# A change to a kernel

A Trainium2 kernel in raw Bass. Each change is traced through the code before it is run; then its result is given, and at the end why.

## The inputs

From the reference program:

~~~python
kernel_name = 'mk_gnn_preln_d2_gnn_r8_2e2e8d'
~~~

The reference program's inputs, by name, type and shape:

~~~text
x: float32 [6250, 160]
src: int32 [200000]
dst: int32 [200000]
edge_attr_3: float32 [200000, 3]
edge_attr_4: float32 [200000, 4]
edge_attr_64: float32 [200000, 64]
node_vec1: float32 [6250, 1]
L0_gnn_W_skip0: float32 [64, 96]
L0_gnn_W_skip1: float32 [32, 32]
L0_gnn_W_nl0: float32 [64, 64]
L0_gnn_W_nl1: float32 [32, 32]
L0_gnn_W_fc1: float32 [64, 64]
L0_gnn_W_fc2: float32 [64, 224]
L0_gnn_W_out_s: float32 [96, 96]
L0_gnn_W_out_v: float32 [128, 32]
L1_gnn_lin1_ws: float32 [64, 64]
L1_gnn_lin1_wv: float32 [32, 32]
L1_gnn_fc_w1: float32 [64, 64]
L1_gnn_fc_w2: float32 [64, 224]
L1_gnn_sc_ws: float32 [64, 96]
L1_gnn_sc_wv: float32 [32, 32]
L1_gnn_lin2_ws: float32 [96, 96]
L1_gnn_lin2_wv: float32 [128, 32]
~~~

## The kernel

This version passes the check below. Parts that the changes do not touch are left out, as marked.

~~~python
import numpy as np
import concourse.bass as bass
from concourse import mybir
from contextlib import ExitStack
FP32 = mybir.dt.float32
INT32 = mybir.dt.int32
ALU = mybir.AluOpType
ACT = mybir.ActivationFunctionType
AX = mybir.AxisListType
P = 125
NODES = 6250
EDGES = 200000
S_CH, V_CH = 64, 32
# ... lines 14 to 20 stand in the diff
WCOLS = 224
SIGNED = WCOLS + 32
MSG = 96 + 3 * 128
OUT = 96 + 3 * V_CH
FEATS = 352
ROW = 256
SUMS = 2 * 97
X_ROUNDS = ((4, 5), (6, 7), (0, 1), (2, 3))
NEAR = 64
QUARTER = 32
ACCS = 4
ACC_ROWS = NODES + 2 * P
LANES = 128
WINDOW = 128
ZERO_PARTS = 6
# ... lines 36 to 42 stand in the diff
         (1, 0, 32, 160, "out_v", 64), (1, 32, 96, 96, "out_v", 0), (1, 96, 128, 128, "out_v", 0),
         (2, 0, 32, 128, "out_v", 32), (2, 32, 96, 160, "out_v", 0), (2, 96, 128, 0, "out_s", 64),
         (3, 0, 32, 96, "out_v", 96), (3, 32, 64, 128, "out_v", 96), (3, 64, 96, 160, "out_v", 96))
WHOLE_COLS = ((128, 0, 160), (128, 96, 192), (128, 0, 192), (96, 96, 192))
TILE_MSG = 608
BLOCKS = TILE_MSG // 32
def bc(ap, axis, n):
    ap = ap.unsqueeze(axis)
    shape = list(ap.shape)
    shape[axis] = n
    return ap.to_broadcast(shape)
def due(n, least=1):
    return not isinstance(n, int) or n >= least
def loop(engine, first, end, body, peel=1):
    for i in range(first, first + peel):
        body(i)
    with engine.Fori(first + peel, end) as i:
        body(i)
def exists(i):
    return not isinstance(i, int) or i >= 0
class Phase:
    pass
def allocate(nc, ctx):
    k = Phase()
    def sb(name, shape, dt=FP32):
        return ctx.enter_context(nc.sbuf_tensor(name, shape, dt))
    k.zero = sb("zero", [128, ZERO_COLS])
    k.zeroed = [ctx.enter_context(nc.semaphore(f"zeroed{l}")) for l in (0, 1)]
    k.ident = sb("ident", [128, 128])
    k.falling = sb("falling", [P, 1])
# ... lines 73 to 79 stand in the diff
    k.near_i = sb("near_i", [128, GROUPS, 2], INT32)
    k.near_rows = sb("near_rows", [128, GROUPS])
    k.moved = sb("moved", [128, GROUPS])
# ... lines 83 to 90 stand in the diff
    k.out_s = [sb(f"out_s{l}", [96, 96]) for l in (0, 1)]
    k.out_v = [sb(f"out_v{l}", [128, V_CH]) for l in (0, 1)]
    k.map_q = [sb(f"map_q{l}", [128, 64]) for l in (0, 1)]
# ... lines 94 to 99 stand in the diff
    k.rhat = nc.dram_tensor("rhat", [P, GROUPS * G * 3], FP32).ap()
# ... lines 101 to 106 stand in the diff
def zero_past_nodes(engine, k, layer):
    rows = k.acc[layer][0][NODES:ACC_ROWS, :].rearrange("r c -> (r c)").rearrange("(p f) -> p f", p=128)
    engine.dma_start(rows, k.zero[:, 0:PAST_COLS]).then_inc(k.zeroed[layer], 16)
ZEROINGS = (ACCS - 1) * ZERO_PARTS + 1
def setup_phase(nc, k, w, ea3, attr, dst_col):
    ctx = ExitStack()
    with ctx:
        def sb(name, shape, dt=FP32):
            return ctx.enter_context(nc.sbuf_tensor(name, shape, dt))
        def sem(name):
            return ctx.enter_context(nc.semaphore(name))
# ... lines 118 to 124 left out
        PART = GROUPS // 2
        dst = sb("dst", [P, GROUPS, G], INT32)
        ends_p = sb("ends_p", [P, 8, 2 * PART])
        ends = sb("ends", [PART, 16])
        ends_row = sb("ends_row", [128, PART, 16])
# ... lines 130 to 142 left out
        step = sb("step", [128, GROUPS])
# ... lines 144 to 148 left out
        s_cleared, s_weights = sem("cleared"), sem("weights")
        s_ea = [sem(f"ea_in{c}") for c in range(CHUNKS)]
        s_sum, s_norm, s_step, s_unit, s_stored = (
            sem("sum_sq"), sem("norm"), sem("dve_step"), sem("unit"), sem("rhat_stored"))
        s_filled, s_mask = sem("filled"), sem("masks")
        s_dst, s_ends_p, s_ends_ps, s_ends, s_spans, s_last = (
            sem("dst_in"), sem("ends_p"), sem("ends_psum"), sem("ends"), sem("spans"),
            sem("last"))
        block = ctx.enter_context(nc.Block())
        @block.sync
        def _(sp):
# ... lines 160 to 177 stand in the diff
                    (k.map_q[l][0:64, 0:32], w[l]["out_v"][0:64, :]),
                    (k.map_q[l][64:128, 32:64], w[l]["out_v"][64:128, :]),
                    (k.map_yz[l][0:64, 0:32], w[l]["out_v"][64:128, :]),
                    (k.map_yz[l][64:128, 32:64], w[l]["out_v"][64:128, :]),
                ):
                    sp.dma_start(to, of).then_inc(s_weights, 16)
                    n += 1
                for half in (0, 64):
                    for to, of, size in ((W_SS, 0, 64), (W_SV, 64, 64), (W_VV, 128, 32),
                                         (W_DOT, 160, 32), (W_CROSS, 192, 32)) + (
                                             ((W_MINUS, 192, 32),) if l else ()):
                        sp.dma_start(fc2[half:half + 64, to:to + size],
                                     w[l]["fc2"][:, of:of + size]).then_inc(s_weights, 16)
                        n += 1
            for part, lo, hi, col, name, row in WHOLE:
                cols = 96 if name == "out_s" else V_CH
# ... lines 194 to 211 stand in the diff
            pool.iota(iota_ri[:, :], pattern=[[1, WINDOW]], base=0, channel_multiplier=0).then_inc(s_mask, 1)
            pool.iota(iota_pi[:, :], pattern=[[0, 1]], base=0, channel_multiplier=1).then_inc(s_mask, 1)
            pool.memset(k.ident[:, :], 0.0).then_inc(s_filled, 1)
            pool.iota(k.falling[:, :].bitcast(INT32), pattern=[[0, 1]], base=(127 + 62) << 23,
                      channel_multiplier=-(1 << 23)).then_inc(s_mask, 1)
            pool.wait_ge(s_filled, 1)
# ... lines 218 to 230 stand in the diff
                    act.wait_ge(s_unit, c)
                nc.scalar.activation(nrm[:, :], ss[:, :], ACT.Sqrt).then_inc(s_norm, 1)
        @block.tensor
        def _(pe):
            pe.wait_ge(s_mask, 5)
            pe.wait_ge(s_ends_p, 8)
            for c in range(8):
                for part in (0, 1):
                    ins = nc.tensor.transpose(k.banks[c][0:PART, part * P:(part + 1) * P],
                                              ends_p[:, c, part * PART:(part + 1) * PART], k.ident[0:P, 0:P])
                ins.then_inc(s_ends_ps, 1)
        @block.vector
        def _(dve):
# ... lines 244 to 246 left out
            for c in range(8):
                lo = 2 * PART * (c % 4)
                nc.vector.tensor_reduce(ends_p[:, c, :], quarters_of[:, lo:lo + 2 * PART, :], AX.X,
                                        ALU.min if c < 4 else ALU.max).then_inc(s_ends_p, 1)
            for l in (0, 1):
# ... lines 252 to 258 stand in the diff
                nc.vector.tensor_tensor(sq[:, :], ea[:, c, :], ea[:, c, :], ALU.mult).then_inc(s_step, 1)
                dve.wait_ge(s_step, 2 * c + 1)
                nc.vector.tensor_reduce(ss[:, :], sq[:, :].rearrange("p (e i) -> p e i", i=3), AX.X,
                                        ALU.add).then_inc(s_sum, 1)
                dve.wait_ge(s_norm, c + 1)
                nc.vector.reciprocal(inv[:, :], nrm[:, :]).then_inc(s_step, 1)
                dve.wait_ge(s_step, 2 * c + 2)
                nc.vector.tensor_tensor(v, v, bc(inv[:, :], 2, 3), ALU.mult).then_inc(s_unit, 1)
            dve.wait_ge(s_mask, 5)
            nc.vector.tensor_copy(k.trash[:, :], k.trash_i[:, :])
# ... lines 269 to 279 stand in the diff
            first, final = of_quarter[:, 0:8, :, :], of_quarter[:, 8:16, :, :]
            def by_parts(x):
                return x[:, :, :].rearrange("p (e g) h -> p e g h", e=8)
            nc.vector.tensor_scalar(iota_m[0:NEAR, :], iota_p[0:NEAR, :], 0.0, None, ALU.add)
            nc.vector.tensor_scalar(iota_m[NEAR:128, :], iota_p[NEAR:128, :], -float(NEAR), None, ALU.add)
            for q in range(4):
                rows = slice(QUARTER * q, QUARTER * (q + 1))
                nc.vector.tensor_scalar(iota_q[rows, :], iota_p[rows, :], -float(QUARTER * q), None, ALU.add)
# ... lines 288 to 300 left out
            for h in (0, 1):
                rows = slice(NEAR * h, NEAR * (h + 1))
                last = nc.vector.tensor_scalar(k.near_rows[rows, :], least[rows, :, h],
                                               float(NODES - NEAR), iota_m[rows, 0:1], ALU.min, ALU.add)
            last.then_inc(s_last, 1)
# ... lines 306 to 308 left out
            for q in range(4):
                rows = slice(QUARTER * q, QUARTER * (q + 1))
                nc.vector.scalar_tensor_tensor(k.lift[rows, :], k.quarter[rows, :, q], iota_q[rows, 0:1],
                                               k.base[rows, :], ALU.add, ALU.subtract)
            nc.vector.tensor_reduce(near_widest[:, :], near_span[:, :], AX.X, ALU.max).then_inc(s_last, 1)
# ... lines 314 to 319 left out
            nc.vector.tensor_reduce(widest[:, :], span[:, :], AX.X, ALU.max).then_inc(s_last, 1)
# ... lines 321 to 323 left out
            nc.vector.scalar_tensor_tensor(fits[:, :], widest[:, :], float(WINDOW), near_fits[:, :], ALU.is_lt,
                                           ALU.mult).then_inc(s_last, 1)
            dve.wait_ge(s_last, 6)
            nc.vector.scalar_tensor_tensor(k.narrow[:, :], least_step[:, :], 0.0, fits[:, :], ALU.is_ge, ALU.mult)
            dve.wait_ge(s_weights, 16 * n_weights)
# ... lines 329 to 332 left out
            for weights, lo, hi, factor in (
# ... lines 334 to 338 left out
                (k.map_yz[1], 64, 96, f1[1]), (k.map_yz[1], 96, 128, f1[2]),
# ... lines 340 to 346 stand in the diff
                part = weights[lo:hi, :]
                nc.vector.tensor_scalar(part, part, factor, None, ALU.mult)
            minus = k.fc2[1][:, W_MINUS:SIGNED]
            nc.vector.tensor_scalar(minus, minus, -1.0, None, ALU.mult)
            for m, lo, hi, factor in ((0, 0, 64, cs), (0, 64, 128, cv), (1, 0, 128, cv), (2, 0, 96, cv),
                                      (2, 96, 128, cs * r3), (3, 0, 32, -cv * r2), (3, 32, 64, cv * r2),
# ... lines 353 to 399 stand in the diff
                program(ACCS if combine else 0)
                return
            narrow = engine.value_load(k.narrow[0:1, 0:1], min_val=0, max_val=1)
            with engine.If(narrow):
                program(2)
            with engine.Else():
                program(ACCS)
# ... lines 407 to 577 stand in the diff
        def sb(name, shape, dt=FP32):
            return ctx.enter_context(nc.sbuf_tensor(f"e{layer}_{name}", shape, dt))
        def two(name, shape, dt=FP32):
            return [sb(f"{name}{b}", shape, dt) for b in (0, 1)]
        def sem(name):
            return ctx.enter_context(nc.semaphore(f"e{layer}_{name}"))
        def sems(name, n=2):
            return [sem(f"{name}{m}") for m in range(n)]
# ... lines 586 to 607 left out
        turned = two("turned", [128, 3, P])
        mapped = two("mapped", [P, G, ROW])
# ... lines 610 to 631 left out
        indexed, features, loaded, gathered = sems("indexed"), sems("features"), sems("loaded"), sems("gathered")
# ... lines 633 to 649 left out
        summed = [added[0][3], added[1][3]]
# ... lines 651 to 654 left out
        LAST = GROUPS // 2 - 1
        block = ctx.enter_context(nc.Block())
# ... lines 657 to 678 left out
        def _(sp):
            def program(x_window):
# ... lines 681 to 696 left out
                def load_keys(i, b):
                    g, b = i * 2 + (b - 1), 1 - b
                    col = keycol[:, bass.ds(g * G, G)]
# ... lines 700 to 704 left out
                def load_rows(i, b):
                    if due(i):
                        sp.wait_ge(hot_ready, i * 2 + (b - 1))
                    for h in (0, 1):
                        lo = h * (G // 2 * P)
# ... lines 710 to 721 left out
                def both(i, last=False):
                    part = i - 2 if layer == 0 and isinstance(i, int) else None
# ... lines 724 to 778 left out
                def both(i):
                    for b in (0, 1):
                        load_rows_of(i, b)
                        load_edges(i, b)
                        if exists(i - 2):
                            store_window(i - 2, b)
# ... lines 785 to 827 left out
                def both(i):
                    for b in (0, 1):
                        before_gathers(i, b)
                        for j in range(G):
                            gather(i, b, j)
                            if exists(i - 2):
                                scatter(i - 2, b, j)
# ... lines 835 to 844 left out
                def both(i):
                    for b in (0, 1):
                        pool.wait_ge(indexed[b], (i + 1) * 16)
                        if due(i):
                            pool.wait_ge(messages[b], i)
                        pool.sem_inc(passed, 1)
                        for j in range(G):
                            pool.indirect_dma_start(xg[b][:, j, :], None, k.table[layer],
                                                    bass.IndirectOffsetOnAxis(ap=idx_in[b][:, j:j + 1], axis=0)
                                                    ).then_inc(gathered[b], 16)
# ... lines 855 to 965 left out
                def both(i):
                    for b in (0, 1):
                        slot(i, b)
# ... lines 969 to 1034 left out
                def both(i):
                    for b in (0, 1):
                        if not final(i, b):
                            weights(*after(i, b))
                        sums(i, b)
                        if not (isinstance(i, int) and i == LAST):
                            hidden(i + 1, b)
                        merge(i, b)
                        rows_of(i, b)
# ... lines 1044 to 1136 left out
                def both(i):
                    for b in (0, 1):
                        slot(i, b)
# ... lines 1140 to 1172 left out
        def _(dve):
# ... lines 1174 to 1199 left out
                    def reached(l):
                        dve.wait_ge(level, n * 6 + (3 * half + l))
# ... lines 1202 to 1246 left out
                def both(i, last=False):
                    for b in (0, 1):
                        products(i, b, last)
                        if exists(i - 1):
                            finish(i - 1, b)
                        nc.vector.tensor_copy(kept[b][:, :, :], vec_in[b][:, :, :])
                        one = before(i, b)
                        three = before(*before(*one))
                        if exists(three[0]):
                            slots(*three)
                        if exists(one[0]):
                            same_keys(*one)
# ... lines 1259 to 1276 left out
            def windows():
# ... lines 1278 to 1298 left out
                def products(i, b):
                    W = all_w_ps[0:P, :].rearrange("p (g w) -> p g w", w=SIGNED)
                    X, M = xg[b][0:P, :, :], msg[b]
# ... lines 1302 to 1326 left out
                def both(i):
                    for b in (0, 1):
                        products(i, b)
                        if not final(i, b):
                            one_hots_of(*after(i, b))
                        moves(i, b)
# ... lines 1333 to 1351 left out
    ctx = ExitStack()
# ... lines 1353 to 1394 left out
~~~

## The check

Each version is built for the chip and then run in the instruction-level simulator with its race detector on. The run must end, and the outputs must be finite and agree with the reference within bounds. A version can fail by a data race, a semaphore race, a deadlock, NaN or inf, wrong values, a read of memory that it has not written, or a refusal by the build. The simulator fills memory that was never written with NaN and refuses most reads of bytes that still belong to an earlier tile.

## Change 1, to the kernel above

~~~diff
--- before.py
+++ after.py
@@ -14,7 +14,6 @@
 CH = S_CH + 3 * V_CH
 NT = NODES // P
 NB = 5
-STEPS = NT // NB
 G = 8
 GROUPS = EDGES // (P * G)
 HID = 64
@@ -36,7 +35,7 @@
 ZERO_COLS = ACC_ROWS * OUT // 128 // ZERO_PARTS
 PAST_COLS = (ACC_ROWS - NODES) * OUT // 128
 MAPS = CH + OUT
-MAPS_A = MAPS - 2 * V_CH
+LOADS = 3
 BANK = 512
 W_SS, W_VV, W_SV, W_DOT, W_CROSS, W_MINUS = 0, 64, 96, 160, 192, 224
 WHOLE = ((0, 0, 64, 0, "out_s", 0), (0, 64, 96, 96, "out_v", 64), (0, 96, 128, 128, "out_v", 64),
@@ -73,7 +72,7 @@
     k.limit = sb("limit", [P, 1])
     k.trash_i = sb("trash_i", [LANES, 1], INT32)
     k.trash = sb("trash", [LANES, 1])
-    k.attr_c = sb("attr_c", [P, NT])
+    k.attr_c = sb("attr_c", [128, NT])
     k.iota_row = sb("iota_row", [128, WINDOW])
     k.base = sb("base", [128, GROUPS])
     k.base_i = sb("base_i", [128, GROUPS], INT32)
@@ -83,8 +82,8 @@
     k.lift = sb("lift", [128, GROUPS])
     k.quarter = sb("quarter", [128, GROUPS, 4])
     k.narrow = sb("narrow", [128, 1], INT32)
-    k.maps_a = [sb(f"maps_a{l}", [128, MAPS_A]) for l in (0, 1)]
-    k.maps_b = [sb(f"maps_b{l}", [V_CH, 2 * V_CH]) for l in (0, 1)]
+    k.maps_a = [sb(f"maps_a{l}", [128, MAPS]) for l in (0, 1)]
+    k.maps_b = [sb(f"maps_b{l}", [128, 2 * V_CH]) for l in (0, 1)]
     k.fc1 = [sb(f"fc1_{l}", [128, 128]) for l in (0, 1)]
     k.fc2 = [sb("fc2_0", [128, WCOLS]), sb("fc2_1", [128, SIGNED])]
     k.whole = sb("whole", [128, 4, OUT])
@@ -94,6 +93,7 @@
     k.map_yz = [sb(f"map_yz{l}", [128, 64]) for l in (0, 1)]
     k.psum = ctx.enter_context(nc.psum_tensor("psum", [128, 8 * BANK], FP32))
     k.banks = [k.psum[:, n * BANK:(n + 1) * BANK] for n in range(8)]
+    k.node_signals = node_signals(nc, ctx)
     k.table = [nc.dram_tensor(f"table{l}", [NODES, CH], FP32).ap() for l in (0, 1)]
     k.x1 = nc.dram_tensor("x1", [P, NT * CH], FP32).ap()
     k.spans = nc.dram_tensor("spans", [GROUPS // 2, 16], FP32).ap()
@@ -101,6 +101,23 @@
     k.acc = [[nc.dram_tensor(f"acc{l}_{n}", [ACC_ROWS, OUT], FP32).ap() for n in range(ACCS)]
              for l in (0, 1)]
     return k
+def node_signals(nc, ctx):
+    s = Phase()
+    def signal(name):
+        return Signal(ctx.enter_context(nc.semaphore(f"nodes_{name}")))
+    s.loaded = [signal(f"loaded{b}") for b in range(LOADS)]
+    s.x1_stored = [signal(f"x1_stored{b}") for b in (0, 1)]
+    s.maps_stored = [signal(f"maps_stored{b}") for b in (0, 1)]
+    s.dve_step, s.summed, s.gated = signal("dve_step"), signal("summed"), signal("gated")
+    s.x1_ready, s.centred, s.squared = signal("x1_ready"), signal("centred"), signal("squared")
+    s.var_ready, s.std_ready, s.normed = signal("var_ready"), signal("std_ready"), signal("normed")
+    s.transposed, s.turned, s.mapped = signal("transposed"), signal("turned"), signal("mapped")
+    s.copied = signal("copied")
+    s.by_name = {"dve_step": s.dve_step, "summed": s.summed, "gated": s.gated, "x1_ready": s.x1_ready,
+                 "centred": s.centred, "squared": s.squared, "var_ready": s.var_ready, "std_ready": s.std_ready,
+                 "normed": s.normed, "transposed": s.transposed, "turned": s.turned, "mapped": s.mapped,
+                 "copied": s.copied}
+    return s
 def zero_part(engine, k, layer, n, m):
     view = k.acc[layer][n].rearrange("r c -> (r c)").rearrange("(p f) -> p f", p=128)
     engine.dma_start(view[:, m * ZERO_COLS:(m + 1) * ZERO_COLS], k.zero[:, :]).then_inc(k.zeroed[layer], 16)
@@ -160,18 +177,25 @@
             sp.dma_start(dst[:, :, :].rearrange("p g j -> p (g j)"), dst_col).then_inc(s_dst, 16)
             for c in range(CHUNKS):
                 sp.dma_start(ea[:, c, :], ea3[:, c * EC * 3:(c + 1) * EC * 3]).then_inc(s_ea[c], 16)
-            sp.dma_start(k.attr_c[:, :], attr).then_inc(s_weights, 16)
+            by_node = attr.rearrange("p t -> (p t)")
+            whole = (STEP_COUNT - 1) * STEP
+            sp.dma_start(k.attr_c[:, 0:NT - NB].rearrange("p (n t) -> p n t", t=NB),
+                         by_node[0:whole].rearrange("(n p t) -> p n t", p=128, t=NB)).then_inc(s_weights, 16)
+            sp.dma_start(k.attr_c[0:lanes_of(STEP_COUNT - 1), NT - NB:NT],
+                         by_node[whole:NODES].rearrange("(p t) -> p t", t=NB)).then_inc(s_weights, 16)
             sp.wait_ge(s_cleared, 1)
-            n = 1
+            n = 2
             for l in (0, 1):
                 a, b, fc1, fc2 = k.maps_a[l], k.maps_b[l], k.fc1[l], k.fc2[l]
-                t0 = 128 + 96
+                t0 = CH + 96
                 for to, of in (
-                    (a[0:64, 0:64], w[l]["lin_s"]), (a[0:64, 128:224], w[l]["skip_s"]),
+                    (a[0:64, 0:64], w[l]["lin_s"]), (a[0:64, CH:t0], w[l]["skip_s"]),
                     (a[64:96, 64:96], w[l]["lin_v"]), (a[96:128, 96:128], w[l]["lin_v"]),
-                    (b[:, 0:32], w[l]["lin_v"]),
                     (a[64:96, t0:t0 + 32], w[l]["skip_v"]), (a[96:128, t0 + 32:t0 + 64], w[l]["skip_v"]),
-                    (b[:, 32:64], w[l]["skip_v"]),
+                    (b[0:32, 0:32], w[l]["lin_v"]), (b[0:32, 32:64], w[l]["skip_v"]),
+                    (b[32:64, 0:32], w[l]["lin_v"]), (b[32:64, 32:64], w[l]["skip_v"]),
+                    (b[64:96, 0:32], w[l]["lin_v"]), (b[64:96, 32:64], w[l]["skip_v"]),
+                    (b[96:128, 0:32], w[l]["lin_v"]), (b[96:128, 32:64], w[l]["skip_v"]),
                     (fc1[0:64, 0:64], w[l]["fc1"]), (fc1[64:128, 64:128], w[l]["fc1"]),
                     (k.out_s[l][:, :], w[l]["out_s"]),
                     (k.out_v[l][:, :], w[l]["out_v"]),
@@ -194,18 +218,12 @@
                 sp.dma_start(k.whole[lo:hi, part, col:col + cols],
                              w[1][name][row:row + hi - lo, :]).then_inc(s_weights, 16)
                 n += 1
-            sp.wait_ge(s_ends, 8)
-            sp.dma_start(k.spans, ends[:, :]).then_inc(s_spans, 16)
-            sp.wait_ge(s_spans, 16)
-            sp.dma_start(ends_row[:, :, :].rearrange("p g e -> p (g e)"),
-                         k.spans.rearrange("(o g) e -> o (g e)", o=1).to_broadcast([128, 8 * GROUPS])
-                         ).then_inc(s_spans, 16)
             for c in range(CHUNKS):
                 sp.wait_ge(s_unit, c + 1)
                 sp.dma_start(k.rhat[:, c * EC * 3:(c + 1) * EC * 3], ea[:, c, :]).then_inc(s_stored, 16)
             sp.wait_ge(s_stored, 16 * CHUNKS)
             sp.wait_ge(s_weights, 16 * n)
-        n_weights = 1 + 2 * (16 + 10) + 2 + len(WHOLE)
+        n_weights = 2 + 2 * (22 + 10) + 2 + len(WHOLE)
         @block.gpsimd
         def _(pool):
             pool.iota(k.trash_i[:, :], pattern=[[0, 1]], base=NODES, channel_multiplier=1).then_inc(s_mask, 1)
@@ -218,13 +236,14 @@
             pool.affine_select(out=k.ident[:, :], in_=k.ident[:, :], compare_op=ALU.not_equal, fill=1.0,
                                base=0, pattern=[[-1, 128]], channel_multiplier=1).then_inc(s_mask, 1)
             pool.wait_ge(s_mask, 5)
-            pool.wait_ge(s_cleared, 1)
-            zero_past_nodes(pool, k, 0)
-            for copy in range(1, ACCS):
-                for m in range(ZERO_PARTS):
-                    zero_part(pool, k, 0, copy, m)
         @block.scalar
         def _(act):
+            act.wait_ge(s_ends, 8)
+            act.dma_start(k.spans, ends[:, :]).then_inc(s_spans, 16)
+            act.wait_ge(s_spans, 16)
+            act.dma_start(ends_row[:, :, :].rearrange("p g e -> p (g e)"),
+                          k.spans.rearrange("(o g) e -> o (g e)", o=1).to_broadcast([128, 8 * GROUPS])
+                          ).then_inc(s_spans, 16)
             for c in range(CHUNKS):
                 act.wait_ge(s_sum, c + 1)
                 if c:
@@ -252,7 +271,11 @@
                 for weights in (k.maps_a[l], k.maps_b[l], k.fc1[l], k.map_q[l], k.map_yz[l]):
                     nc.vector.memset(weights[:, :], 0.0)
             nc.vector.memset(k.whole[:, :, :], 0.0).then_inc(s_cleared, 1)
-            steps = 0
+            for c in range(8):
+                dve.wait_ge(s_ends_ps, c + 1)
+                nc.vector.tensor_reduce(ends[:, 2 * c:2 * c + 2],
+                                        k.banks[c][0:PART, 0:2 * P].rearrange("r (a p) -> r a p", a=2), AX.X,
+                                        ALU.min if c < 4 else ALU.max).then_inc(s_ends, 1)
             for c in range(CHUNKS):
                 v = ea[:, c, :].rearrange("p (e i) -> p e i", i=3)
                 dve.wait_ge(s_ea[c], 16)
@@ -269,11 +292,6 @@
             nc.vector.tensor_scalar(k.limit[:, :], k.falling[:, :], 2.5, None, ALU.mult)
             nc.vector.tensor_copy(k.iota_row[:, :], iota_ri[:, :])
             nc.vector.tensor_copy(iota_p[:, :], iota_pi[:, :]).then_inc(s_last, 1)
-            for c in range(8):
-                dve.wait_ge(s_ends_ps, c + 1)
-                nc.vector.tensor_reduce(ends[:, 2 * c:2 * c + 2],
-                                        k.banks[c][0:PART, 0:2 * P].rearrange("r (a p) -> r a p", a=2), AX.X,
-                                        ALU.min if c < 4 else ALU.max).then_inc(s_ends, 1)
             dve.wait_ge(s_spans, 32)
             dve.wait_ge(s_last, 1)
             of_quarter = ends_row[:, :, :].rearrange("p (g h) e -> p e g h", h=4)
@@ -340,7 +358,7 @@
                 (k.out_s[0], 0, 96, 1 / 32.0),
                 (k.out_v[0], 0, 64, f0[0]), (k.out_v[0], 64, 96, f0[1]), (k.out_v[0], 96, 128, f0[2]),
                 (k.maps_a[1], 0, 64, S_CH ** -0.5), (k.maps_a[1], 64, 128, V_CH ** -0.5),
-                (k.maps_b[1], 0, 32, V_CH ** -0.5),
+                (k.maps_b[1], 0, 128, V_CH ** -0.5),
                 (k.out_s[1], 0, 64, cs), (k.out_s[1], 64, 96, cs * r3),
                 (k.out_v[1], 0, 64, f1[0]), (k.out_v[1], 64, 96, f1[1]), (k.out_v[1], 96, 128, f1[2]),
             ):
@@ -353,47 +371,44 @@
                                       (3, 64, 96, cv * r2)):
                 part = k.whole[lo:hi, m, :]
                 nc.vector.tensor_scalar(part, part, factor, None, ALU.mult)
+STEP = 128 * NB
+STEP_COUNT = -(-NODES // STEP)
+TABLE, SKIP = slice(0, CH), slice(CH, MAPS)
+def lanes_of(n):
+    return min(STEP, NODES - n * STEP) // NB
+def step_rows(flat, n):
+    return flat[n * STEP:n * STEP + lanes_of(n) * NB, :].rearrange("(p t) c -> p (t c)", t=NB)
+class Signal:
+    def __init__(self, semaphore):
+        self.semaphore, self.base = semaphore, 0
+    def reached(self, engine, n):
+        engine.wait_ge(self.semaphore, self.base + n)
 def node_phase(nc, k, phase, x_in, x_out):
     combine, project = phase > 0, phase < 2
+    s = k.node_signals
+    x_in = x_in.rearrange("p (t c) -> (p t) c", c=CH)
+    if x_out is not None:
+        x_out = x_out.rearrange("p (t c) -> (p t) c", c=CH)
     ctx = ExitStack()
     with ctx:
         def sb(name, shape, dt=FP32):
             return ctx.enter_context(nc.sbuf_tensor(f"nodes{phase}_{name}", shape, dt))
-        def sem(name):
-            return ctx.enter_context(nc.semaphore(f"n{phase}_{name}"))
-        x = [sb(f"x{b}", [P, NB, CH]) for b in (0, 1)]
+        def some(name, shape, count=2):
+            return [sb(f"{name}{b}", shape) for b in range(count)]
+        x = some("x", [128, NB, CH], LOADS)
         if combine:
-            acc = [sb(f"acc{b}", [P, ACCS, NB, OUT]) for b in (0, 1)]
-            gate = sb("gate", [P, NB, 96])
-            y = sb("y", [P, NB, CH])
-            x1 = sb("sum", [P, NB, CH])
+            acc = some("acc", [128, ACCS, NB, OUT], LOADS)
+            gate, y, x1 = some("gate", [128, NB, 96]), sb("y", [128, NB, CH]), some("sum", [128, NB, CH])
         if project:
-            cent = sb("cent", [P, NB, CH])
-            square = sb("square", [P, NB, CH])
-            sum_x, mean, sum_sq, var, std, rstd = (
-                sb(name, [P, NB]) for name in ("sum_x", "mean", "sum_sq", "var", "std", "rstd"))
-            h = sb("h", [P, NB, CH])
-            hT_a = sb("hT_a", [128, NB, P])
-            hT_b = sb("hT_b", [V_CH, NB, P])
-            maps = sb("maps", [P, NB, MAPS])
+            cent, square = some("cent", [128, NB, CH]), some("square", [128, NB, CH])
+            var, std = some("var", [128, NB]), some("std", [128, NB])
+            sum_x, mean, sum_sq, rstd = (sb(name, [128, NB]) for name in ("sum_x", "mean", "sum_sq", "rstd"))
+            h_a, h_b = some("h_a", [128, NB, 128]), some("h_b", [128, NB * V_CH])
+            hT_a, hT_b = some("hT_a", [128, NB, 128]), some("hT_b", [128, 2, 128])
+            maps = some("maps", [128, NB, MAPS])
             maps_a, maps_b = k.maps_a[phase], k.maps_b[phase]
-        in_dma = [sem(f"in_dma{b}") for b in (0, 1)]
-        dve_done = sem("dve_done")
-        if combine:
-            gated, x1_stored = sem("gated"), sem("x1_stored")
-        if project:
-            std_ready, table_stored, skip_stored = sem("std_ready"), sem("table_stored"), sem("skip_stored")
-            transposed, hT_ready, mapped, maps_ready = (
-                sem("transposed"), sem("hT_ready"), sem("mapped"), sem("maps_ready"))
         last = phase - 1
-        order = (["pairs", "pre", "scaled", "scalars", "vectors", "x1"] if combine else []) + (
-            ["sum_x", "mean", "cent", "square", "sum_sq", "var", "rstd", "h"] if project else [])
-        if phase == 1:
-            order.remove("scaled")
-        def upto(n, name):
-            return n * len(order) + (order.index(name) + 1)
-        PRE = "scaled" if phase == 2 else "pre"
-        IN_USED = "x1" if combine else "cent"
+        src = x1 if combine else x
         block = ctx.enter_context(nc.Block())
         def choose(engine, program):
             if phase < 2:
@@ -407,171 +422,229 @@
         @block.sync
         def _(sp):
             def program(copies):
-                def load(n, b):
-                    sp.dma_start(x[b][:, :, :].rearrange("p t c -> p (t c)"),
-                                 x_in[:, bass.ds(n * (NB * CH), NB * CH)]).then_inc(in_dma[b], 16)
+                def load(n):
+                    b, p = n % LOADS, lanes_of(n)
+                    sp.dma_start(x[b][0:p, :, :].rearrange("p t c -> p (t c)"),
+                                 step_rows(x_in, n)).then_inc(s.loaded[b].semaphore, 16)
                     for a in range(copies):
-                        sums = k.acc[last][a][0:NODES, :].rearrange("(p t) c -> p (t c)", p=P)
-                        sp.dma_start(acc[b][:, a, :, :].rearrange("p t c -> p (t c)"),
-                                     sums[:, bass.ds(n * (NB * OUT), NB * OUT)]).then_inc(in_dma[b], 16)
-                load(0, 0)
-                load(1, 1)
-                with sp.Fori(1, STEPS // 2) as i:
-                    for b in (0, 1):
-                        sp.wait_ge(dve_done, upto(i * 2 + (b - 2), IN_USED))
-                        load(i * 2 + b, b)
+                        sp.dma_start(acc[b][0:p, a, :, :].rearrange("p t c -> p (t c)"),
+                                     step_rows(k.acc[last][a], n)).then_inc(s.loaded[b].semaphore, 16)
+                def store_x1(n):
+                    p = lanes_of(n)
+                    s.x1_ready.reached(sp, n + 1)
+                    sp.dma_start(step_rows(x_out, n), x1[n % 2][0:p, :, :].rearrange("p t c -> p (t c)")
+                                 ).then_inc(s.x1_stored[n % 2].semaphore, 16)
+                def store_maps(n):
+                    b, p = n % 2, lanes_of(n)
+                    s.copied.reached(sp, (n + 1) * NB)
+                    for flat, part in ((k.table[phase], TABLE), (k.acc[phase][0], SKIP)):
+                        sp.dma_start(flat[n * STEP:n * STEP + p * NB, :].rearrange("(p t) c -> p t c", t=NB),
+                                     maps[b][0:p, :, part]).then_inc(s.maps_stored[b].semaphore, 16)
+                for n in range(STEP_COUNT + 3):
+                    if n == 0:
+                        for m in range(min(LOADS - 1, STEP_COUNT)):
+                            load(m)
+                    if n + LOADS - 1 < STEP_COUNT:
+                        if n:
+                            (s.x1_ready if combine else s.centred).reached(sp, n)
+                        load(n + LOADS - 1)
+                    if combine and 0 <= n - 1 < STEP_COUNT:
+                        store_x1(n - 1)
+                    if project and 0 <= n - 3 < STEP_COUNT:
+                        store_maps(n - 3)
+                for b in (0, 1):
+                    steps = len(range(b, STEP_COUNT, 2))
+                    if combine:
+                        s.x1_stored[b].reached(sp, 16 * steps)
+                    if project:
+                        s.maps_stored[b].reached(sp, 32 * steps)
             choose(sp, program)
+        if phase == 0:
+            @block.gpsimd
+            def _(pool):
+                zero_past_nodes(pool, k, 0)
+                for copy in range(1, ACCS):
+                    for m in range(ZERO_PARTS):
+                        zero_part(pool, k, 0, copy, m)
         @block.vector
         def _(dve):
+            tt = nc.vector.tensor_tensor
             def program(copies):
-                def both(i):
-                    for b in (0, 1):
-                        n = i * 2 + b
-                        src = x1 if combine else x[b]
-                        dve.wait_ge(in_dma[b], (i + 1) * (16 * (1 + copies)))
+                done = 0
+                def step(ins):
+                    nonlocal done
+                    done += 1
+                    ins.then_inc(s.dve_step.semaphore, 1)
+                    s.dve_step.reached(dve, done)
+                def summed(n):
+                    b, p = n % LOADS, lanes_of(n)
+                    A, pre = acc[b][0:p, :, :, :], acc[b][0:p, 0, :, :]
+                    s.loaded[b].reached(dve, 16 * (1 + copies) * (n // LOADS + 1))
+                    if copies == 4:
+                        both = A[:, 0:2, :, :].rearrange("p a t c -> p (a t c)")
+                        step(tt(both, both, A[:, 2:4, :, :].rearrange("p a t c -> p (a t c)"), ALU.add))
+                    if phase == 2:
+                        step(tt(pre, pre, A[:, 1, :, :], ALU.add))
+                        tt(pre, pre, bc(k.attr_c[0:p, n * NB:(n + 1) * NB], 2, OUT),
+                           ALU.mult).then_inc(s.summed.semaphore, 1)
+                    else:
+                        tt(pre, pre, A[:, 1, :, :], ALU.add).then_inc(s.summed.semaphore, 1)
+                def gated(n):
+                    b, g, p = n % LOADS, gate[n % 2], lanes_of(n)
+                    pre = acc[b][0:p, 0, :, :]
+                    s.summed.reached(dve, n + 1)
+                    s.gated.reached(dve, n + 1)
+                    tt(y[0:p, :, 0:S_CH], pre[:, :, 0:S_CH], g[0:p, :, 0:S_CH], ALU.mult)
+                    step(tt(y[0:p, :, S_CH:CH].rearrange("p t (c m) -> p t c m", c=3),
+                            pre[:, :, 96:OUT].rearrange("p t (c m) -> p t c m", c=3),
+                            bc(g[0:p, :, S_CH:96], 2, 3), ALU.mult))
+                    if n > 1:
+                        s.x1_stored[n % 2].reached(dve, 16 * (n // 2))
+                    tt(x1[n % 2][0:p, :, :], x[b][0:p, :, :], y[0:p, :, :], ALU.add).then_inc(s.x1_ready.semaphore, 1)
+                def centred(n):
+                    b, p = n % 2, lanes_of(n)
+                    of = src[b if combine else n % LOADS][0:p, :, :]
+                    if combine:
+                        s.x1_ready.reached(dve, n + 1)
+                    else:
+                        s.loaded[n % LOADS].reached(dve, 16 * (n // LOADS + 1))
+                    step(nc.vector.tensor_reduce(sum_x[0:p, :], of, AX.X, ALU.add))
+                    step(nc.vector.tensor_scalar(mean[0:p, :], sum_x[0:p, :], 1.0 / CH, None, ALU.mult))
+                    tt(cent[b][0:p, :, :], of, bc(mean[0:p, :], 2, CH), ALU.subtract).then_inc(s.centred.semaphore, 1)
+                def spread(n):
+                    b, p = n % 2, lanes_of(n)
+                    s.squared.reached(dve, n + 1)
+                    step(nc.vector.tensor_reduce(sum_sq[0:p, :], square[b][0:p, :, :], AX.X, ALU.add))
+                    nc.vector.tensor_scalar(var[b][0:p, :], sum_sq[0:p, :], 1.0 / CH, 1e-5, ALU.mult,
+                                            ALU.add).then_inc(s.var_ready.semaphore, 1)
+                def normed(n):
+                    b, p = n % 2, lanes_of(n)
+                    s.std_ready.reached(dve, n + 1)
+                    step(nc.vector.reciprocal(rstd[0:p, :], std[b][0:p, :]))
+                    s.centred.reached(dve, n + 1)
+                    if n > 1:
+                        s.transposed.reached(dve, n - 1)
+                    by = bc(rstd[0:p, :], 2, 128)
+                    nc.vector.scalar_tensor_tensor(h_a[b][0:p, :, :], cent[b][0:p, :, 0:128], 0.0, by, ALU.max, ALU.mult)
+                    nc.vector.scalar_tensor_tensor(
+                        h_b[b][0:p, :].rearrange("p (t c) -> p t c", c=V_CH), cent[b][0:p, :, 128:CH], 0.0,
+                        bc(rstd[0:p, :], 2, V_CH), ALU.max, ALU.mult).then_inc(s.normed.semaphore, 1)
+                if combine:
+                    summed(0)
+                for n in range(STEP_COUNT + 1):
+                    if combine and n + 1 < STEP_COUNT:
+                        summed(n + 1)
+                    if n < STEP_COUNT:
                         if combine:
-                            A, pre = acc[b], acc[b][:, 0, :, :]
-                            if copies == 4:
-                                nc.vector.tensor_tensor(A[:, 0:2, :, :].rearrange("p a t c -> p (a t c)"),
-                                                        A[:, 0:2, :, :].rearrange("p a t c -> p (a t c)"),
-                                                        A[:, 2:4, :, :].rearrange("p a t c -> p (a t c)"),
-                                                        ALU.add).then_inc(dve_done, 1)
-                                dve.wait_ge(dve_done, upto(n, "pairs"))
-                            nc.vector.tensor_tensor(pre, pre, A[:, 1, :, :], ALU.add
-                                                    ).then_inc(dve_done, 1 if copies == 4 else 2)
-                            dve.wait_ge(dve_done, upto(n, "pre"))
-                            if phase == 2:
-                                nc.vector.tensor_tensor(
-                                    pre, pre, bc(k.attr_c[:, bass.ds(n * NB, NB)], 2, OUT),
-                                    ALU.mult).then_inc(dve_done, 1)
-                            dve.wait_ge(gated, n + 1)
-                            nc.vector.tensor_tensor(y[:, :, 0:S_CH], pre[:, :, 0:S_CH], gate[:, :, 0:S_CH],
-                                                    ALU.mult).then_inc(dve_done, 1)
-                            for c in range(3):
-                                lo = S_CH + V_CH * c
-                                ins = nc.vector.tensor_tensor(
-                                    y[:, :, lo:lo + V_CH], pre[:, :, 96 + V_CH * c:96 + V_CH * (c + 1)],
-                                    gate[:, :, S_CH:96], ALU.mult)
-                            ins.then_inc(dve_done, 1)
-                            dve.wait_ge(dve_done, upto(n, "vectors"))
-                            if due(n):
-                                dve.wait_ge(x1_stored, n * 16)
-                            nc.vector.tensor_tensor(x1[:, :, :], x[b][:, :, :], y[:, :, :],
-                                                    ALU.add).then_inc(dve_done, 1)
-                            dve.wait_ge(dve_done, upto(n, "x1"))
+                            gated(n)
                         if project:
-                            nc.vector.tensor_reduce(sum_x[:, :], src[:, :, :], AX.X, ALU.add).then_inc(dve_done, 1)
-                            dve.wait_ge(dve_done, upto(n, "sum_x"))
-                            nc.vector.tensor_scalar(mean[:, :], sum_x[:, :], 1.0 / CH, None,
-                                                    ALU.mult).then_inc(dve_done, 1)
-                            dve.wait_ge(dve_done, upto(n, "mean"))
-                            nc.vector.tensor_tensor(cent[:, :, :], src[:, :, :], bc(mean[:, :], 2, CH),
-                                                    ALU.subtract).then_inc(dve_done, 1)
-                            dve.wait_ge(dve_done, upto(n, "cent"))
-                            nc.vector.tensor_tensor(square[:, :, :], cent[:, :, :], cent[:, :, :],
-                                                    ALU.mult).then_inc(dve_done, 1)
-                            dve.wait_ge(dve_done, upto(n, "square"))
-                            nc.vector.tensor_reduce(sum_sq[:, :], square[:, :, :], AX.X, ALU.add).then_inc(dve_done, 1)
-                            dve.wait_ge(dve_done, upto(n, "sum_sq"))
-                            nc.vector.tensor_scalar(var[:, :], sum_sq[:, :], 1.0 / CH, 1e-5, ALU.mult,
-                                                    ALU.add).then_inc(dve_done, 1)
-                            dve.wait_ge(std_ready, n + 1)
-                            nc.vector.reciprocal(rstd[:, :], std[:, :]).then_inc(dve_done, 1)
-                            dve.wait_ge(dve_done, upto(n, "rstd"))
-                            if due(n):
-                                dve.wait_ge(transposed, n)
-                            nc.vector.scalar_tensor_tensor(h[:, :, :], cent[:, :, :], 0.0, bc(rstd[:, :], 2, CH),
-                                                           ALU.max, ALU.mult).then_inc(dve_done, 1)
-                loop(dve, 0, STEPS // 2, both)
+                            centred(n)
+                    if project and n:
+                        normed(n - 1)
+                    if project and n < STEP_COUNT:
+                        spread(n)
+                return done
             choose(dve, program)
         @block.scalar
         def _(act):
-            def transposed_out(n):
-                act.wait_ge(transposed, n + 1)
-                for to, of, rows in ((hT_a, 0, 128), (hT_b, 2, V_CH)):
-                    nc.scalar.activation(
-                        to[:, 0:4, :].rearrange("r t p -> r (t p)"),
-                        k.banks[of][0:rows, 0:4 * P], ACT.Copy).then_inc(hT_ready, 1)
-                nc.scalar.activation(hT_a[:, 4, :], k.banks[1][:, 0:P], ACT.Copy).then_inc(hT_ready, 1)
-                nc.scalar.activation(hT_b[:, 4, :], k.banks[1][0:V_CH, P:2 * P],
-                                     ACT.Copy).then_inc(hT_ready, 1)
-            def maps_out(n):
-                if due(n):
-                    act.wait_ge(table_stored, n * 16)
-                if due(n):
-                    act.wait_ge(skip_stored, n * 16)
+            def sigmoid(n):
+                b, p = n % 2, lanes_of(n)
+                s.summed.reached(act, n + 1)
+                if n > 1:
+                    s.x1_ready.reached(act, n - 1)
+                nc.scalar.activation(gate[b][0:p, :, :], acc[n % LOADS][0:p, 0, :, 0:96],
+                                     ACT.Sigmoid).then_inc(s.gated.semaphore, 1)
+            def squares(n):
+                b, p = n % 2, lanes_of(n)
+                s.centred.reached(act, n + 1)
+                nc.scalar.activation(square[b][0:p, :, :], cent[b][0:p, :, :],
+                                     ACT.Square).then_inc(s.squared.semaphore, 1)
+            def root(n):
+                b, p = n % 2, lanes_of(n)
+                s.var_ready.reached(act, n + 1)
+                nc.scalar.activation(std[b][0:p, :], var[b][0:p, :], ACT.Sqrt).then_inc(s.std_ready.semaphore, 1)
+            def turned(n):
+                b, p = n % 2, lanes_of(n)
+                s.transposed.reached(act, n + 1)
+                nc.scalar.activation(hT_a[b][:, 0:4, 0:p], k.banks[0].rearrange("r (t p) -> r t p", t=4)[:, :, 0:p],
+                                     ACT.Copy)
+                nc.scalar.activation(hT_a[b][:, 4, 0:p], k.banks[1][:, 0:p], ACT.Copy)
+                nc.scalar.activation(hT_b[b][:, 0, 0:p], k.banks[1][:, 128:128 + p], ACT.Copy)
+                nc.scalar.activation(hT_b[b][0:V_CH, 1, 0:p], k.banks[1][0:V_CH, 256:256 + p],
+                                     ACT.Copy).then_inc(s.turned.semaphore, 1)
+            def copied(n):
+                b, p = n % 2, lanes_of(n)
+                if n > 1:
+                    s.maps_stored[b].reached(act, 32 * (n // 2))
                 for t in range(NB):
-                    act.wait_ge(mapped, n * NB + (t + 1))
-                    bank = k.banks[3 + t]
-                    blocks = maps[:, t, :].rearrange("p (h c) -> p h c", c=V_CH)
-                    nc.scalar.activation(maps[:, t, CH:MAPS - V_CH], bank[0:P, 128:MAPS_A], ACT.Copy)
+                    m = n * NB + t
+                    bank = k.banks[2 + m % 6]
+                    s.mapped.reached(act, m + 1)
                     if phase == 1:
-                        by_node = k.attr_c[:, bass.ds(n * NB + t, 1)]
-                        nc.scalar.activation(maps[:, t, 0:128], bank[0:P, 0:128], ACT.Copy, scale=by_node)
-                        nc.scalar.activation(maps[:, t, 128:CH], bank[0:P, MAPS_A:MAPS_A + V_CH], ACT.Copy,
-                                             scale=by_node)
-                        nc.scalar.activation(maps[:, t, MAPS - V_CH:MAPS], bank[0:P, MAPS_A + V_CH:MAPS],
-                                             ACT.Copy).then_inc(maps_ready, 1)
+                        nc.scalar.activation(maps[b][0:p, t, TABLE], bank[0:p, TABLE], ACT.Copy,
+                                             scale=k.attr_c[0:p, m:m + 1])
+                        nc.scalar.activation(maps[b][0:p, t, SKIP], bank[0:p, SKIP],
+                                             ACT.Copy).then_inc(s.copied.semaphore, 1)
                     else:
-                        nc.scalar.activation(maps[:, t, 0:128], bank[0:P, 0:128], ACT.Copy)
-                        nc.scalar.activation(blocks[:, 4:11:6, :],
-                                             bank[0:P, MAPS_A:MAPS].rearrange("p (h c) -> p h c", c=V_CH),
-                                             ACT.Copy).then_inc(maps_ready, 1)
-                act.wait_ge(maps_ready, (n + 1) * NB)
-                rows = k.table[phase].rearrange("(p t) c -> p t c", p=P)
-                act.dma_start(rows[:, bass.ds(n * NB, NB), :], maps[:, :, 0:CH]).then_inc(table_stored, 16)
-                rows = k.acc[phase][0][0:NODES, :].rearrange("(p t) c -> p t c", p=P)
-                act.dma_start(rows[:, bass.ds(n * NB, NB), :], maps[:, :, CH:MAPS]).then_inc(skip_stored, 16)
-            def both(i):
-                for b in (0, 1):
-                    n = i * 2 + b
-                    has_before = project and exists(n - 1)
-                    if combine:
-                        act.wait_ge(dve_done, upto(n, PRE))
-                        nc.scalar.activation(gate[:, :, :], acc[b][:, 0, :, 0:96], ACT.Sigmoid).then_inc(gated, 1)
-                    if has_before:
-                        transposed_out(n - 1)
-                    if combine:
-                        act.wait_ge(dve_done, upto(n, "x1"))
-                        act.dma_start(x_out[:, bass.ds(n * (NB * CH), NB * CH)],
-                                      x1[:, :, :].rearrange("p t c -> p (t c)")).then_inc(x1_stored, 16)
-                    if project:
-                        act.wait_ge(dve_done, upto(n, "var"))
-                        nc.scalar.activation(std[:, :], var[:, :], ACT.Sqrt).then_inc(std_ready, 1)
-                    if has_before:
-                        maps_out(n - 1)
-            loop(act, 0, STEPS // 2, both)
-            if project:
-                transposed_out(STEPS - 1)
-                maps_out(STEPS - 1)
+                        nc.scalar.activation(maps[b][0:p, t, :], bank[0:p, 0:MAPS],
+                                             ACT.Copy).then_inc(s.copied.semaphore, 1)
             if combine:
-                act.wait_ge(x1_stored, STEPS * 16)
-            if project:
-                act.wait_ge(table_stored, STEPS * 16)
-                act.wait_ge(skip_stored, STEPS * 16)
+                sigmoid(0)
+            for n in range(STEP_COUNT + 2):
+                if project and 0 <= n - 1 < STEP_COUNT:
+                    root(n - 1)
+                if combine and n + 1 < STEP_COUNT:
+                    sigmoid(n + 1)
+                if project:
+                    if n < STEP_COUNT:
+                        squares(n)
+                    if 0 <= n - 1 < STEP_COUNT:
+                        turned(n - 1)
+                    if 0 <= n - 2 < STEP_COUNT:
+                        copied(n - 2)
         if project:
             @block.tensor
             def _(pe):
-                def step(n):
-                    pe.wait_ge(dve_done, upto(n, "h"))
-                    if due(n):
-                        pe.wait_ge(hT_ready, n * 4)
+                for n in range(STEP_COUNT):
+                    b, p = n % 2, lanes_of(n)
+                    s.normed.reached(pe, n + 1)
+                    if n:
+                        s.turned.reached(pe, n)
+                    eye = k.ident[0:p, 0:p]
                     for t in range(NB):
-                        bank, col = (0, t * P) if t < 4 else (1, 0)
-                        nc.tensor.transpose(k.banks[bank][:, col:col + P], h[:, t, 0:128], k.ident[0:P, 0:P])
-                        bank, col = (2, t * P) if t < 4 else (1, P)
-                        ins = nc.tensor.transpose(k.banks[bank][0:V_CH, col:col + P], h[:, t, 128:CH],
-                                                  k.ident[0:P, 0:P])
-                    ins.then_inc(transposed, 1)
-                    pe.wait_ge(hT_ready, (n + 1) * 4)
-                    if due(n):
-                        pe.wait_ge(maps_ready, n * NB)
+                        to = k.banks[0][:, t * 128:t * 128 + p] if t < 4 else k.banks[1][:, 0:p]
+                        nc.tensor.transpose(to, h_a[b][0:p, t, :], eye)
+                    nc.tensor.transpose(k.banks[1][:, 128:128 + p], h_b[b][0:p, 0:128], eye)
+                    nc.tensor.transpose(k.banks[1][0:V_CH, 256:256 + p], h_b[b][0:p, 128:CH],
+                                        eye).then_inc(s.transposed.semaphore, 1)
+                    s.turned.reached(pe, n + 1)
                     for t in range(NB):
-                        bank = k.banks[3 + t]
-                        nc.tensor.matmul(bank[0:P, 0:MAPS_A], hT_a[:, t, :], maps_a[:, :], start=True, stop=True)
-                        nc.tensor.matmul(bank[0:P, MAPS_A:MAPS], hT_b[:, t, :], maps_b[:, :], start=True,
-                                         stop=True).then_inc(mapped, 1)
-                loop(pe, 0, STEPS, step)
+                        m = n * NB + t
+                        bank = k.banks[2 + m % 6]
+                        rows = slice(V_CH * (t % 4), V_CH * (t % 4 + 1))
+                        if m >= 6:
+                            s.copied.reached(pe, m - 5)
+                        nc.tensor.matmul(bank[0:p, 0:MAPS], hT_a[b][:, t, 0:p], maps_a[:, :], start=True, stop=False)
+                        nc.tensor.matmul(bank[0:p, 0:MAPS].rearrange("p (h c) -> p h c", c=V_CH)[:, 4:11:6, :],
+                                         hT_b[b][rows, t // 4, 0:p],
+                                         maps_b[rows, :].rearrange("r (h c) -> r h c", c=V_CH), start=False,
+                                         stop=True).then_inc(s.mapped.semaphore, 1)
+    n = STEP_COUNT
+    used = {"dve_step": 0}
+    if combine:
+        used.update(summed=n, gated=n, x1_ready=n, dve_step=n * (2 if phase == 1 else 0))
+        for b in (0, 1):
+            s.x1_stored[b].base += 16 * len(range(b, n, 2))
+    if project:
+        used.update(centred=n, squared=n, var_ready=n, std_ready=n, normed=n, transposed=n, turned=n, mapped=n * NB,
+                    copied=n * NB)
+        used["dve_step"] += n * 4
+        for b in (0, 1):
+            s.maps_stored[b].base += 32 * len(range(b, n, 2))
+    for b in range(LOADS):
+        s.loaded[b].base += 16 * (1 + (ACCS if combine else 0)) * len(range(b, n, LOADS))
+    for name, count in used.items():
+        s.by_name[name].base += count
 def edge_phase(nc, k, layer, ef, idx, idx_rows, keycol, keys, vec, e0=None):
     ctx = ExitStack()
     with ctx:
~~~

### Trace

1. Hunks in order.
- Constants: `STEPS` and `MAPS_A` go, `LOADS = 3` comes.
- Allocations: `k.attr_c` gets 128 lanes, `k.maps_a` 352 columns, `k.maps_b` 128 rows. `node_signals` adds 3+2+2+13 = 20 lasting semaphores.
- Setup: attr arrives in two DMAs, map weights are laid out anew, `n` starts at 2, the spans DMAs move from sp to act, the zeroing moves to node phase 0, and the DVE `ends` reductions move earlier.
- Scaling of `k.maps_b[1]` covers 0:128.
- `node_phase` is rewritten: steps of 640 nodes, unrolled, tripled loads, doubled intermediates, banks 0/1 for transposes, banks 2 to 7 for maps, and running bases per signal.

2. Step geometry. `STEP` = 640, `STEP_COUNT` = 10, and nine steps cover 5760. `lanes_of(9)` = 490//5 = 98. Attr: `k.attr_c[:, 0:45]` takes 9×5 columns and `[0:98, 45:50]` the last 490 values. Column m = n*5+t on lane p is node 640n+5p+t, which equals the `step_rows` order. Lanes 98 to 127 of columns 45:50 stay unwritten, but every use slices `0:p`, so they are never read by the printed code.

3. Weight count. Lin and skip take 6, `b` takes 8, fc1 takes 2, out 2, map_q and map_yz 4: 22. With fc2 10 per layer plus 2 for `W_MINUS`, `2 + 2 * (22 + 10) + 2 + len(WHOLE)` matches `n`. Both sides agree.

4. Map layout. Columns 0:128 of `maps_a` give the table part, 160:256 skip_s, 256:288 and 288:320 skip_v. Blocks 4 (128:160) and 10 (320:352) are left from the memset to 0. `[:, 4:11:6, :]` picks exactly those two of 11 blocks. `maps_b` repeats its 32 rows four times. Is `maps_b[0]` scaled anywhere on rows 0:32 only? Lines 334 to 338 are left out, so this cannot be decided. The printed `maps_b[1]` entry does cover all 128 rows.

5. Setup order. Can act's early `act.wait_ge(s_ends, 8)` close a cycle? `ends` needs `s_ends_ps`, which needs PE, which needs `s_mask` 5 (pool alone: four iotas and the affine_select) and `s_ends_p` 8, given by DVE before its weight memsets. DVE then waits `s_norm`, which act gives after the spans DMAs. Those need only `ends`. No cycle. The second spans DMA is guarded by `s_spans` 16 and DVE reads after 32. PE writes bank c+1 while DVE reads bank c: separate banks.

6. Moved zeroing. `zero_past_nodes` writes rows from 6250, the parts write copies 1 to 3. Stores of phase 0 go to copy 0 below 6250: disjoint. The total is 18+1 = `ZEROINGS`. The wait on `k.zeroed` is in left-out lines. `k.zero` is filled in the setup block, and node phase code already reads `k.ident` across that same block boundary.

7. Loads. sp at n=0 loads 0, 1, 2. At n=1 it waits for 1 of `x1_ready` (or `centred`) and loads 3 into slot 0. At n=7, count 7 frees slot 0 for step 9. In a combine phase the x1 add of step n-1 follows sigmoid (through `gated`) and both y multiplies, so x and acc are free. `loaded[b]` expects 16·(1+copies)·(n//3+1). A new batch on that slot starts only after the earlier one was waited for, so no mixed increments meet a wait.

8. Deadlock in phase 1. DVE iteration n runs summed(n+1), gated(n), centred(n), normed(n-1), spread(n). act runs root(n-1), sigmoid(n+1), squares(n), turned(n-1), copied(n-2). gated(n) needs sigmoid(n), from act iteration n-1. sigmoid(n+1) needs summed(n+1), first in DVE's iteration, and x1_ready n from gated(n-1). normed(n-1) needs root(n-1), which needs spread(n-1). spread(n) needs squares(n), placed before turned(n-1). turned(n-1) needs PE, which needs normed(n-1). All point backwards. gated(n) waits for the x1 store n-2, issued at sp iteration n-1 behind load(n+1), which needs only x1_ready n-1. Tails: DVE reaches normed(9) at 10, act copied(9) at 11, sp store_maps(9) at 12.

9. PE against act. Step n: transposes, wait `turned` n+1, then matmul m waits `copied` m-5. m=6 uses bank 2 and needs 1, the release of m=0. For step 5, m=29 needs copied 24, given in act iteration 6 after turned(5). Banks 0/1 are rewritten only after `turned` n. hT buffer n%2 was last read by step n-2 matmuls; the Trainium skill (TensorE: Matmul & The Clock Gate) has matmuls completing in program order, so transposed n+1 covers them.

10. Accumulation. The first matmul, `start=True`, writes 352 columns with blocks 4 and 10 zero, setting their bits. The second, `start=False`, adds onto them, which PSUM — Partial Sum Buffer says happens where the bit is set. Are the row tiles a hazard? The second uses 32 rows at 0, 32, 64 or 96, the first all 128 rows, so it overlaps every row group. The page's collision is for different row tiles of one tiling mode, and the next full matmul goes to another bank. Both operands start on the same partition. Output of 352 fp32 fits a bank.

11. Transposed layouts. `h_b[0:p, 0:128]` turns into four 32-row groups for t=0..3 at bank 1 columns 128:128+p; t=4 lands in rows 0:32 at 256:256+p. hT_b is indexed `[rows, t // 4]` with rows 0:32 at t=4. Matches. With p=98 every copy is cut to 98 columns and nothing unwritten is read.

12. Doubled intermediates on the other engines. square[b] is rewritten by squares(n) after centred n+1, later on DVE than spread(n-2). cent[b] is rewritten after spread(n-2) saw `squared` and after normed(n-2). var[b] waits through std_ready, std[b] through var_ready. h slots wait `transposed` n-1, maps slots 32·(n//2) from two stores each. gate waits x1_ready n-1. Same-engine reads follow `step` waits. y's first multiply has none of its own, but the second's wait covers it in a FIFO engine.

13. Bases. dve_step per step: phase 0 has 2+1+1 = 4, phase 1 adds 2 = 6; `used` gives 40 and 60. loaded adds 16 or 80 per step. Phase 2 may take the two-copy branch with other counts, but it comes last and counts from its own start. The y vector form keeps component-major order: gate is broadcast over 3, three free dimensions. Spelled out for the Vector instruction, `s3s3d3_tt` takes 3-D patterns.

14. Space. Phase 1 holds about 110 kB per partition beside some tens of kB lasting: well below 208 KiB. The 20 lasting semaphores add to unseen counts.

15. Weighing. No printed line yields a fault. The riskiest new access is the strided `start=False` matmul, closed by the full-width first matmul with zero columns and by `copied` m-5. Residual doubt lies in the unseen scaling of `maps_b[0]`, which would give wrong values, and in the semaphore total. The forecast is a pass.

Verdict before the run: it passes the check (chance of passing: 80 in 100).

### Result

The version failed with a data race.

~~~text
RaceCondition: Single-core race (core 0)
WRITE(nodes2_y) without proper synchronization with prior op READ(nodes2_y) which is DVE instruction #9984, but this WRITE is only synchronized with DVE instructions through #9983.
Prior Instruction I-12693 : DVE TensorTensor wait:S[nodes_x1_stored0]>=144 out=[dt.float32@nodes2_sum0_set:[[800, 128], [1, 800]]] in=[dt.float32@nodes2_x2_set:[[800, 128], [1, 800]], dt.float32@nodes2_y_set:[[800, 128], [1, 800]]] op=AluOpType.add  update:S[nodes_x1_ready]++1
Current Instruction I-12696 : DVE TensorTensor wait:S[nodes_gated]>=20 out=[dt.float32@nodes2_y_set:[[800, 98], [160, 5], [1, 64]]] in=[dt.float32@nodes2_acc0_set:[[3840, 98], [192, 5], [1, 64]], dt.float32@nodes2_gate1_set:[[480, 98], [96, 5], [1, 64]]] op=AluOpType.mult 
  F
~~~

## Trying a fix

The message pairs the x1 add of one step, which reads `y`, with the next step's first write of `y`. The prior add waits `nodes_x1_stored0` 144: base 80 from phase 1 plus 16·4, so n=8. The write has 98 lanes, gate1, acc0 and `nodes_gated` 20 (10+10), so n=9. The change left `y` single and dropped the DVE wait after the add. Phase 1 gets it back in `centred`; phase 2 has none. Until n=8 the `step` in `summed(n + 1)` stands between; before `gated(9)` no `summed(10)` runs, and the last own wait covers only the multiply, #9983. The write needs add n-1 complete: `x1_ready` n, waited for in `gated`, costs no space. `sum_x`, `mean`, `sum_sq` and `rstd` have later `step` waits between uses.

~~~diff
--- before.py
+++ after.py
@@ -495,4 +495,6 @@
                     s.summed.reached(dve, n + 1)
                     s.gated.reached(dve, n + 1)
+                    if n:
+                        s.x1_ready.reached(dve, n)
                     tt(y[0:p, :, 0:S_CH], pre[:, :, 0:S_CH], g[0:p, :, 0:S_CH], ALU.mult)
                     step(tt(y[0:p, :, S_CH:CH].rearrange("p t (c m) -> p t c m", c=3),
~~~

The add of step n-1 gives `x1_ready` n earlier on the same engine, so the wait orders both `y` writes behind its read and cannot close a cycle. No increment, base or byte changes. The race came at the last step of the last node phase, so nearly all of the run lay behind it; what remains is the store of that step and the comparison of values, where unseen scaling is the main doubt. Chance of passing: 90 in 100.

The patched version passed the check.

The pass confirms that the missing order was the race and that no second fault lay behind it in this check; the patched version was not run on a chip. The patch cures the fault. Its wait is needed before step 9 of phase 2 and is redundant elsewhere, since other waits already give that order. It gives up no part of the change. Doubling `y`, as `gate` is doubled, was another place to mend.

## Why change 1 failed

The rule comes from the message: a DVE write needs a wait or an explicit drain that covers the earlier read, even one by DVE itself. Before the change, `dve.wait_ge(dve_done, upto(n, "x1"))` after each add gave that order in both combine phases. Harm on a chip is open (not run): what the Trainium skill (VectorE: DVE Perf Modes) reports as measured is a stale read after a write on one engine, while this pair is a write after a read.

The trace in hindsight. Step 12 went wrong. It noted that "y's first multiply has none of its own, but the second's wait covers it in a FIFO engine". That covers the x1 add reading `y`, but leaves open the next step's write over that read. The same step checked `square`, `cent`, `var`, `h`, `maps` and `gate` for reuse but left out `y`, the only single buffer among those of the combine part (`x`, `acc`, `gate` and `x1` are doubled or tripled). "Same-engine reads follow `step` waits" likewise treated only reads after writes.

Step 8 walked phase 1, and the DVE loop for phase 2 was not followed to its last trip, where `if combine and n + 1 < STEP_COUNT` drops `summed`. In step 15, "No printed line yields a fault" is false: the deciding lines were printed, while the doubt went to unseen ones; the patched version passes without a change to any of those.

To carry over. When a rewrite drops waits between instructions, even of one engine, check each reused buffer, single ones first, for a wait that covers its last read before the next write. Do so in every phase variant and on the last trip, where a skipped stage may have carried that wait.
